# A change to a kernel

A Trainium2 kernel in raw Bass for eight cores. Each change is traced through the code before it is run; then its result is given, and at the end why.

## The reference

~~~python
import numpy as np
import jax
import jax.numpy as jnp
def _softmax(x, axis=-1):
    return jax.nn.softmax(x, axis=axis)
def _gelu(x):
    return jax.nn.gelu(x, approximate=True)
def _silu(x):
    return jax.nn.silu(x)
def _sigmoid(x):
    return jax.nn.sigmoid(x)
def _layernorm(x, axis=-1, eps=1e-05):
    m = jnp.mean(x, axis=axis, keepdims=True)
    v = jnp.var(x, axis=axis, keepdims=True)
    return (x - m) / jnp.sqrt(v + eps)
def _scatter_add(tgt, idx, src, axis=0):
    return tgt.at[idx].add(src)
def _segment_sum(src, seg, n):
    return jax.ops.segment_sum(src, seg, n)
kernel_name = 'mk_adj_resnorm_d1_adj_r2_dd10dc'
def setup_inputs(seed: int=0):
    np.random.seed(seed)
    _w = jnp.asarray
    def _rec_inputs():
        import jax
        import jax.numpy as jnp
        _gk = jax.random.key(seed)
        x = -0.0005207 + 1.001 * jax.random.normal(jax.random.fold_in(_gk, 1), (8192, 128), jnp.float32)
        _w = (1.0 + jnp.arange(8192, dtype=jnp.float32)) ** (-0.5)
        _w = _w / _w.mean()
        _pij = jnp.clip(0.00195312 * _w[:, None] * _w[None, :], 0.0, 1.0)
        _a = jax.random.uniform(jax.random.fold_in(_gk, 2), (8192, 8192)) < _pij
        _a = jnp.logical_or(_a, jnp.eye(8192, dtype=bool))
        _af = _a.astype(jnp.float32)
        _af = _af * jax.random.uniform(jax.random.fold_in(_gk, 3), (8192, 8192), jnp.float32, 0.05, 1)
        adj = _af
        return (x, adj)
    x, adj = _rec_inputs()
    def _L0_gnn_setup():
        import jax, jax.numpy as jnp
        import numpy as np
        ALPHA = 0.1
        N, F = (8192, 128)
        key = jax.random.key(seed)
        k1, k2, k3 = jax.random.split(key, 3)
        x = jax.random.normal(k1, (N, F), dtype=jnp.float32)
        adj = jax.random.uniform(k2, (N, N), dtype=jnp.float32)
        h = jax.random.normal(k3, (N, F), dtype=jnp.float32)
        return {'x': x, 'adj': adj, 'h': h}
    _L0_gnn_all = _L0_gnn_setup()
    _L0_gnn_in = {k: v for k, v in _L0_gnn_all.items() if k in ('h',)}
    del _L0_gnn_all
    return {'x': x, 'adj': adj, 'L0_gnn_h': _L0_gnn_in['h']}
def reference(x, adj, L0_gnn_h):
    import jax
    import jax.numpy as jnp
    def _L0_gnn_ref(x, adj, h):
        import jax, jax.numpy as jnp
        import numpy as np
        ALPHA = 0.1
        N, F = (8192, 128)
        return (1.0 - ALPHA) * (adj @ x) + ALPHA * h
    x = _layernorm(x + _L0_gnn_ref(x, adj, L0_gnn_h), axis=-1)
    return x
_drawn_inputs = setup_inputs
def setup_inputs(seed=0):
    import zlib
    import numpy as np
    out = dict(_drawn_inputs(seed))
    spreads = {}
    factors = {}
    for name, (base, spread) in spreads.items():
        noise = np.random.default_rng([zlib.crc32(name.encode()), seed]).standard_normal(out[name].shape)
        drawn = base * np.exp(spread * noise) if base else spread * noise
        out[name] = jnp.asarray(drawn.astype(out[name].dtype))
    for name, factor in factors.items():
        out[name] = (out[name] * factor).astype(out[name].dtype)
    return out
~~~

## The kernel

This version passes the check below. Lines that stand in the diff are not repeated here, as marked.

~~~python
from contextlib import ExitStack
import numpy as np
import concourse.bass as bass
from concourse import mybir
from concourse.alu_op_type import AluOpType as ALU
CORES = 8
P = 128
N = 8192
F = 128
C = 4
W = C * P
# ... lines 12 to 82 stand in the diff
        def sbuf(name, shape, dtype=fp32):
            return ctx.enter_context(nc.sbuf_tensor(name, shape, dtype))
        def psum(name):
            return ctx.enter_context(nc.psum_tensor(name, [P, W], fp32))
        def sem(name):
            return ctx.enter_context(nc.semaphore(name))
# ... lines 89 to 110 stand in the diff
        inverse = sbuf("inverse", [P, G, C])
        ratio = sbuf("ratio", [P, G, C])
# ... lines 113 to 421 stand in the diff
    x, adj, h = (np.asarray(a) for a in (x, adj, L0_gnn_h))
    adj_blocks = adj.reshape(CORES, G, P, C, T, P, C)
    x_tiles = x.reshape(T, P, C * F)
    h_blocks = h.reshape(CORES, G, P, C * F)
    arrays = []
# ... lines 427 to 439 stand in the diff
    args = [nc.dram_tensor(name, a.shape, fp32, kind="ExternalInput").ap() for name, a in arrays[0].items()]
    out = nc.dram_tensor("out", (P, G, C * F), fp32, kind="ExternalOutput").ap()
    build(nc, *args, out)
    results = run_bass_kernel_spmd(nc, arrays, core_ids=list(range(CORES))).results
    return np.concatenate([r["out"].transpose(1, 0, 2).reshape(G * W, F) for r in results])
~~~

## The check

Each version is built for the chip and then run in the instruction-level simulator with its race detector on. The run must end, and the outputs must be finite and agree with the reference within bounds. A version can fail by a data race, a semaphore race, a deadlock, NaN or inf, wrong values, a read of memory that it has not written, or a refusal by the build. The simulator fills memory that was never written with NaN and refuses most reads of bytes that still belong to an earlier tile. The race detector takes semaphore waits and drains, with what follows from them, as order. Queue order serves between TensorE's matmuls and transposes, except in the row-tile case below; on another engine it does not order a compute instruction's write after an earlier compute instruction's read, whatever the distance. It also counts as data races, when nothing orders them, two engines on one PSUM bank and 32-partition quadrant, reads included; two matmuls from different row tiles of one tiling mode into one bank and quadrant; and two Pool instructions in which different Q7 cores both read or both write the same 16 partitions, the cores being counted from each operand's start partition. A wait on an engine's compute instruction covers its earlier compute instructions. Most reads of SBUF or PSUM bytes last written under another tensor's name are refused, padding included.

## Change 1, to the kernel above

~~~diff
--- before.py
+++ after.py
@@ -12,71 +12,88 @@
 G = N // W // CORES
 T = N // W
 KS = N // P
-HALVES = 2
-PART = C // HALVES
+PART = C // 2
 HALF = PART * P
 ALPHA = 0.1
 KEEP = 1.0 - ALPHA
-EPS = 1e-5
-RAW_COLUMNS, HEAD_COLUMNS, REST_COLUMNS = 16384, 6144, 6144
-PAIRED = [1] * 3 + [2] * 14 + [1] * 14
-FIRST = [2] * 5 + [1] * 8
-HALF_FROM = 1 + sum(PAIRED)
-DIRECT = [KS - 2, KS - 1]
-HALF_SIZES = [[2] * 9, [2] * 7 + [1] * 2]
-ALL_ROWS = (0, C)
-ROWS_OF_HALF = [(0, PART), (PART, C)]
-def pieces_of(groups):
+EPS = 1e-5 / (KEEP * KEEP)
+RAW_COLUMNS, HEAD_COLUMNS, REST_COLUMNS = 16384, 7168, 7168
+OWN_SIZES = [C, C]
+LATE_FROM = 36
+LATE_SIZES = [8, 8, 8, 4]
+DIRECT_BLOCKS = LATE_SIZES[-1]
+DIRECT_FROM = KS - DIRECT_BLOCKS
+OWN = sum(OWN_SIZES)
+LATE = KS - LATE_FROM
+ALONE = [1, 1, 2, 2, 2]
+WITH_X = [2] * 14
+FIRST = [2] * 14
+LOW_HALF = [4] * 7
+HIGH_HALF = [4] * 5 + [2] + [1] * 2
+def pieces_of(gs, k, sizes, row, row_end):
     pieces = []
-    for gs, k, sizes, rows in groups:
-        for size in sizes:
-            pieces.append((gs, k, size, rows))
-            k += size
+    for size in sizes:
+        pieces.append((gs, k, size, row, row_end))
+        k += size
+    assert k in (OWN, LATE_FROM, DIRECT_FROM, KS)
     return pieces
-PIECES = pieces_of([((0,), 0, [1], ALL_ROWS), ((1,), 0, [1], ALL_ROWS), ((0, 1), 1, PAIRED, ALL_ROWS),
-                    ((0,), HALF_FROM, FIRST, ALL_ROWS)])
-BULK = len(PIECES)
-PIECES += pieces_of([((1,), HALF_FROM, sizes, rows) for sizes, rows in zip(HALF_SIZES, ROWS_OF_HALF)])
-OPENS_HALF = [BULK, BULK + len(HALF_SIZES[0])]
-END_OF_HALF = [BULK + len(HALF_SIZES[0]) - 1, len(PIECES) - 1]
-LAST_OF = [max(n for n in range(BULK) if g in PIECES[n][0]) for g in range(G)]
-assert HALF_FROM + sum(FIRST) == HALF_FROM + sum(HALF_SIZES[0]) == HALF_FROM + sum(HALF_SIZES[1]) + len(DIRECT) == KS
-def columns(piece):
-    gs, _, blocks, (row, row_end) = piece
-    return blocks * len(gs) * (row_end - row) * P
-ENDS = np.cumsum([columns(piece) for piece in PIECES]).tolist()
+PIECES = pieces_of((0, 1), 0, ALONE, 0, C)
+X_FROM = len(PIECES)
+PIECES += pieces_of((0, 1), OWN, WITH_X, 0, C)
+X_TO = len(PIECES)
+PIECES += pieces_of((0,), LATE_FROM, FIRST, 0, C)
+LOW = len(PIECES)
+PIECES += pieces_of((1,), LATE_FROM, LOW_HALF, 0, PART)
+HIGH = len(PIECES)
+PIECES += pieces_of((1,), LATE_FROM, HIGH_HALF, PART, C)
+LAST_OF = [LOW - 1, X_TO - 1]
+OPENS_HALF = [LOW, HIGH]
+END_OF_HALF = [HIGH - 1, len(PIECES) - 1]
+DIRECTS = [(2, DIRECT_FROM, 4), (3, DIRECT_FROM, 2), (3, DIRECT_FROM + 2, 2)]
+def x_columns(i):
+    return PIECES[i][2] * F if X_FROM <= i < X_TO else 0
+def columns(i):
+    gs, _, blocks, row, row_end = PIECES[i]
+    return x_columns(i) + blocks * len(gs) * (row_end - row) * P
+ENDS = np.cumsum([P * columns(i) for i in range(len(PIECES))]).tolist()
+DIRECT_ENDS = (ENDS[-1] + np.cumsum([P * P * blocks for _, _, blocks in DIRECTS])).tolist()
+OWN_BEFORE = {0: 0, 3: 1}
+LATE_BEFORE = {9: 0, 12: 1, 15: 2, 18: 3}
+H_BEFORE = 7
 LOADS = []
-for n, (gs, k, _, _) in enumerate(PIECES):
-    if 0 in gs and k % C == 0:
-        LOADS.append(("x", k // C))
+for n in range(len(PIECES)):
+    if n in OWN_BEFORE:
+        LOADS.append(("own", OWN_BEFORE[n]))
+    if n in LATE_BEFORE:
+        LOADS.append(("late", LATE_BEFORE[n]))
     LOADS.append(("adj", n))
-RINGED = len(LOADS)
-LOADS += [("direct", n) for n in range(len(DIRECT))]
 AT = {load: i for i, load in enumerate(LOADS)}
+RINGED = [load for load in LOADS if load[0] == "adj" or load[0] == "late" and load[1] < len(LATE_SIZES) - 1]
 def around(sizes, ring_columns):
     places, over, at = [], [], 0
     for size in sizes:
         if at + size > ring_columns:
             at = 0
         meets = [n for n, place in enumerate(places) if place.start < at + size and at < place.stop]
-        over.append(max(meets, default=-1) + 1)
+        over.append(max(meets, default=-1))
         places.append(slice(at, at + size))
         at += size
     return places, over
-LOAD_SIZES = [C * F if what == "x" else columns(PIECES[i]) for what, i in LOADS[:RINGED]]
-PIECE_SIZES = [columns(piece) for piece in PIECES]
-RAW_PLACE, RAW_NEEDS = around(LOAD_SIZES, RAW_COLUMNS)
-HEAD_PLACE, HEAD_NEEDS = around(PIECE_SIZES, HEAD_COLUMNS)
-REST_PLACE, REST_NEEDS = around(PIECE_SIZES, REST_COLUMNS)
-COPY_AFTER, TURN_AFTER, VAR_AFTER, HALF_STD_AFTER, NEWTON_AFTER, NEWTON_STEPS = 4, 5, 7, 10, 10, 4
-ROWS_T_AFTER, HALF_TURN_AFTER, HALF_VAR_AFTER, HALF_HALF_STD_AFTER, HALF_NEWTON_AFTER, CENTER_AFTER = 3, 4, 6, 8, 8, 6
+RAW_PLACE, RAW_OVER = around([columns(i) if what == "adj" else LATE_SIZES[i] * F for what, i in RINGED], RAW_COLUMNS)
+RAW_PLACE = dict(zip(RINGED, RAW_PLACE))
+RAW_NEEDS = {load: AT[RINGED[over]] + 1 if over >= 0 else 0 for load, over in zip(RINGED, RAW_OVER)}
+HEAD_PLACE, HEAD_OVER = around([columns(i) for i in range(len(PIECES))], HEAD_COLUMNS)
+REST_PLACE, REST_OVER = around([columns(i) for i in range(len(PIECES))], REST_COLUMNS)
+RESIDUAL_AT, LAY_AT = 9, 11
+COPY_AT = [LOW + 2, X_TO + 3]
+ROOT_AT = [LOW + 7, HIGH + 6]
+NORMALISE_AT = [LOW + 9, LOW + 10]
+VAR_AT = [LOW + 5, HIGH + 4]
+STD_AT = [LOW + 8, HIGH + 7]
+LAST_T_AT = HIGH + 2
+TURN_AT = [LOW + 4, HIGH + 3]
 UNITS = [(0, 0, C), (1, 0, PART), (1, PART, C)]
-BY_ACT = [C, 0, 1]
-RESIDUAL_AT = [5 + 3 * g for g in range(G)]
-SPLIT_AT = [at + 2 for at in RESIDUAL_AT]
-LAY_AT = [at + 3 for at in SPLIT_AT]
-DIRECT_COLUMNS = PART * P
-def build(nc, x, adj, h, out):
+def build(nc, adj, x_own, x_late, h, out):
     fp32, fp32r = mybir.dt.float32, mybir.dt.float32r
     ACT = mybir.ActivationFunctionType
     with ExitStack() as ctx:
@@ -89,22 +106,24 @@
         raw = sbuf("raw", [P, RAW_COLUMNS])
         head = sbuf("head", [P, HEAD_COLUMNS], fp32r)
         rest = sbuf("rest", [P, REST_COLUMNS], fp32r)
-        x_head = sbuf("x_head", [P, KS * F], fp32r)
-        x_rest = sbuf("x_rest", [P, KS * F], fp32r)
+        own = sbuf("own", [P, OWN * F])
+        own_head = sbuf("own_head", [P, OWN * F], fp32r)
+        own_rest = sbuf("own_rest", [P, OWN * F], fp32r)
+        late_head = sbuf("late_head", [P, LATE * F], fp32r)
+        late_rest = sbuf("late_rest", [P, LATE * F], fp32r)
+        last_x = sbuf("last_x", [P, DIRECT_BLOCKS * F])
+        direct = [sbuf(f"direct_{n}", [P, blocks * P]) for n, (_, _, blocks) in enumerate(DIRECTS)]
         identity = sbuf("identity", [P, P])
-        identity_r = sbuf("identity_r", [P, P], fp32r)
-        residual = sbuf("residual", [P, G, C * F])
-        residual_head = sbuf("residual_head", [P, G, C * F], fp32r)
-        residual_rest = sbuf("residual_rest", [P, G, C * F], fp32r)
+        lift = sbuf("lift", [P, P])
+        residual = sbuf("residual", [P, G * C * F])
         y_t = sbuf("y_t", [P, G, W])
         last_t = sbuf("last_t", [P, W])
-        direct = sbuf("direct", [P, len(DIRECT), DIRECT_COLUMNS])
-        x_direct = sbuf("x_direct", [P, len(DIRECT) * F])
-        centered = sbuf("centered", [P, G, C * F])
+        centered = sbuf("centered", [P, PART * F])
         normed = sbuf("normed", [P, G, C * F])
         stats = sbuf("stats", [P, G, C, 6])
         mean_var = sbuf("mean_var", [P, G, C, 2])
-        minus_mean = sbuf("minus_mean", [P, G, C])
+        minus_mean = sbuf("minus_mean", [P, 1])
+        shift = sbuf("shift", [P, G, C])
         eps_quarter = sbuf("eps_quarter", [P, 1])
         unused_root = sbuf("unused_root", [P, 1])
         half_std = sbuf("half_std", [P, G, C])
@@ -113,309 +132,323 @@
         std = sbuf("std", [P, G, C])
         rstd = sbuf("rstd", [P, G, C])
         acc = [psum(f"acc_{g}") for g in range(G)]
-        tail = [psum(f"tail_{part}") for part in range(HALVES)]
-        rows = [[psum(f"rows_{g}_{part}") for part in range(HALVES)] for g in range(G)]
+        tail = [psum(f"tail_{part}") for part in range(2)]
+        rows = [psum("rows_first"), psum("rows_low")]
+        rows_chunk = [psum("rows_2"), psum("rows_3")]
         landed = {load: sem(f"{load[0]}_landed_{load[1]}") for load in LOADS}
         h_landed = sem("h_landed")
+        direct_landed = [sem(f"direct_landed_{n}") for n in range(len(DIRECTS))]
         head_ready = sem("head_ready")
         rest_ready = sem("rest_ready")
         piece_used = sem("piece_used")
-        residual_steps = sem("residual_steps")
-        residual_head_ready = sem("residual_head_ready")
-        residual_rest_ready = sem("residual_rest_ready")
+        residual_ready = sem("residual_ready")
         y_t_ready = [sem(f"y_t_ready_{g}") for g in range(G)]
-        x_direct_ready = sem("x_direct_ready")
         last_t_ready = sem("last_t_ready")
-        rows_ready = [sem(f"rows_ready_{u}") for u in range(len(UNITS))]
+        rows_ready = [sem(f"rows_ready_{u}") for u in range(2)]
+        chunk_ready = [sem(f"chunk_ready_{c}") for c in range(PART, C)]
         stats_ready = sem("stats_ready")
-        var_ready = sem("var_ready")
+        var_ready = [sem(f"var_ready_{u}") for u in range(len(UNITS))]
         minus_mean_ready = sem("minus_mean_ready")
-        half_std_ready = sem("half_std_ready")
-        centered_ready = [sem(f"centered_ready_{u}") for u in range(len(UNITS))]
+        half_std_ready = [sem(f"half_std_ready_{u}") for u in range(len(UNITS))]
         std_steps = sem("std_steps")
-        rstd_ready = sem("rstd_ready")
-        normed_by_dve = [sem(f"normed_by_dve_{u}") for u in range(len(UNITS))]
+        rstd_ready = [sem(f"rstd_ready_{u}") for u in range(len(UNITS))]
+        shift_ready = [sem(f"shift_ready_{u}") for u in range(2)]
+        centered_by_act = sem("centered_by_act")
+        centered_by_dve = sem("centered_by_dve")
         normed_by_act = [sem(f"normed_by_act_{u}") for u in range(len(UNITS))]
+        normed_by_dve = sem("normed_by_dve")
         stored = sem("stored")
         zeroed = sem("zeroed")
+        lift_zeroed = sem("lift_zeroed")
         identity_ready = sem("identity_ready")
-        identity_r_ready = sem("identity_r_ready")
+        lift_ready = sem("lift_ready")
         eps_ready = sem("eps_ready")
         block = ctx.enter_context(nc.Block())
+        def late_columns(n):
+            start = sum(LATE_SIZES[:n]) * F
+            return slice(start, start + LATE_SIZES[n] * F)
+        def own_columns(n):
+            return slice(n * C * F, (n + 1) * C * F)
         def raw_of(load):
-            return raw[:, RAW_PLACE[AT[load]]]
+            what, n = load
+            if what == "own":
+                return own[:, own_columns(n)]
+            if load not in RAW_PLACE:
+                return last_x[:, :]
+            return raw[:, RAW_PLACE[load]]
         def head_of(load):
-            what, i = load
-            return x_head[:, i * C * F:(i + 1) * C * F] if what == "x" else head[:, HEAD_PLACE[i]]
+            what, n = load
+            if what == "own":
+                return own_head[:, own_columns(n)]
+            return late_head[:, late_columns(n)] if what == "late" else head[:, HEAD_PLACE[n]]
         def rest_of(load):
-            what, i = load
-            return x_rest[:, i * C * F:(i + 1) * C * F] if what == "x" else rest[:, REST_PLACE[i]]
+            what, n = load
+            if what == "own":
+                return own_rest[:, own_columns(n)]
+            return late_rest[:, late_columns(n)] if what == "late" else rest[:, REST_PLACE[n]]
         def rows_of(g, c):
-            return rows[g][c // PART][:, c % PART * F:(c % PART + 1) * F]
+            if g == 1 and c >= PART:
+                return rows_chunk[c - PART][:, 0:F]
+            return rows[g][:, c * F:(c + 1) * F]
         def chunks_of(u):
-            g, low, high = UNITS[u]
-            return slice(low, high)
-        def by_dve(u):
-            g, low, high = UNITS[u]
-            return range(low, high - BY_ACT[u])
-        def by_act(u):
-            g, low, high = UNITS[u]
-            return range(high - BY_ACT[u], high)
+            return slice(UNITS[u][1], UNITS[u][2])
         @block.sync
         def _(sp):
-            for load in LOADS[:RINGED]:
-                what, i = load
-                if RAW_NEEDS[AT[load]]:
-                    sp.wait_ge(rest_ready, RAW_NEEDS[AT[load]])
-                if what == "x":
-                    source = x[i]
+            for load in LOADS:
+                what, n = load
+                if load in RAW_NEEDS and RAW_NEEDS[load]:
+                    sp.wait_ge(rest_ready, RAW_NEEDS[load])
+                if what == "own":
+                    source = x_own[:, own_columns(n)]
+                elif what == "late":
+                    source = x_late[:, late_columns(n)]
                 else:
-                    source = adj[P * (ENDS[i] - columns(PIECES[i])):P * ENDS[i]].rearrange("(p w) -> p w", p=P)
+                    source = adj[ENDS[n] - P * columns(n):ENDS[n]].rearrange("(p w) -> p w", p=P)
                 sp.dma_start(raw_of(load), source).then_inc(landed[load], 16)
-                if load == ("adj", 3):
-                    sp.dma_start(residual[:, :, :], h).then_inc(h_landed, 16)
-            for n in range(len(DIRECT)):
-                start = P * (ENDS[-1] + n * DIRECT_COLUMNS)
-                source = adj[start:start + P * DIRECT_COLUMNS].rearrange("(p w) -> p w", p=P)
-                sp.dma_start(direct[:, n, :], source).then_inc(landed["direct", n], 16)
-            for u, (g, low, high) in enumerate(UNITS):
-                if len(by_dve(u)):
-                    sp.wait_ge(normed_by_dve[u], 1)
-                if len(by_act(u)):
-                    sp.wait_ge(normed_by_act[u], 1)
+                if load == ("adj", H_BEFORE - 1):
+                    sp.dma_start(residual[:, :], h).then_inc(h_landed, 16)
+            for n, (_, _, blocks) in enumerate(DIRECTS):
+                source = adj[DIRECT_ENDS[n] - P * P * blocks:DIRECT_ENDS[n]].rearrange("(p w) -> p w", p=P)
+                sp.dma_start(direct[n][:, :], source).then_inc(direct_landed[n], 16)
+            for u in range(2):
+                g, low, high = UNITS[u]
+                sp.wait_ge(normed_by_act[u], 1)
                 sp.dma_start(out[:, g, low * F:high * F], normed[:, g, low * F:high * F]).then_inc(stored, 16)
+            sp.wait_ge(normed_by_act[2], 1)
+            sp.wait_ge(normed_by_dve, 1)
+            sp.dma_start(out[:, 1, PART * F:C * F], normed[:, 1, PART * F:C * F]).then_inc(stored, 16)
             sp.wait_ge(stored, 16 * len(UNITS))
         @block.gpsimd
         def _(pool):
             nc.gpsimd.memset(eps_quarter[:, :], EPS / 4).then_inc(eps_ready, 1)
             nc.gpsimd.memset(identity[:, :], 0.0).then_inc(zeroed, 1)
+            nc.gpsimd.memset(lift[:, :], 0.0).then_inc(lift_zeroed, 1)
             pool.wait_ge(zeroed, 1)
             nc.gpsimd.affine_select(out=identity[:, :], in_=identity[:, :], compare_op=ALU.not_equal,
                                     fill=1.0, base=0, pattern=[[-1, P]],
                                     channel_multiplier=1).then_inc(identity_ready, 1)
+            pool.wait_ge(lift_zeroed, 1)
+            nc.gpsimd.affine_select(out=lift[:, :], in_=lift[:, :], compare_op=ALU.not_equal,
+                                    fill=1.0 / KEEP, base=0, pattern=[[-1, P]],
+                                    channel_multiplier=1).then_inc(lift_ready, 1)
         @block.scalar
         def _(act):
             def copy_acc(g):
                 act.wait_ge(piece_used, LAST_OF[g] + 1)
-                nc.scalar.activation(y_t[:, g, :], acc[g][:, :], ACT.Copy, scale=KEEP).then_inc(y_t_ready[g], 1)
+                nc.scalar.copy(y_t[:, g, :], acc[g][:, :]).then_inc(y_t_ready[g], 1)
             def make_half_std(u):
                 g = UNITS[u][0]
-                act.wait_ge(var_ready, u + 1)
+                act.wait_ge(var_ready[u], 1)
                 nc.scalar.activation(half_std[:, g, chunks_of(u)], mean_var[:, g, chunks_of(u), 1], ACT.Sqrt,
-                                     scale=0.25, bias=eps_quarter[:, :]).then_inc(half_std_ready, 1)
-            def center(u, c):
+                                     scale=0.25, bias=eps_quarter[:, :]).then_inc(half_std_ready[u], 1)
+            def normalise(u, low, high):
                 g = UNITS[u][0]
-                act.wait_ge(minus_mean_ready, u + 1)
-                nc.scalar.activation(centered[:, g, c * F:(c + 1) * F], rows_of(g, c), ACT.Identity,
-                                     bias=minus_mean[:, g, c:c + 1]).then_inc(centered_ready[u], 1)
-            def scale(u):
-                g = UNITS[u][0]
-                act.wait_ge(centered_ready[u], len(by_act(u)))
-                act.wait_ge(rstd_ready, u + 1)
-                for c in by_act(u):
-                    last = nc.scalar.activation(normed[:, g, c * F:(c + 1) * F], centered[:, g, c * F:(c + 1) * F],
-                                                ACT.Copy, scale=rstd[:, g, c:c + 1])
-                last.then_inc(normed_by_act[u], 1)
-            def split_residual(g):
-                act.wait_ge(residual_steps, 2 * (g + 1))
-                nc.scalar.copy(residual_head[:, g, :], residual[:, g, :]).then_inc(residual_head_ready, 1)
+                act.wait_ge(shift_ready[u], 1)
+                for c in range(low, high):
+                    last = nc.scalar.activation(normed[:, g, c * F:(c + 1) * F], rows_of(g, c), ACT.Identity,
+                                                scale=rstd[:, g, c:c + 1], bias=shift[:, g, c:c + 1])
+                if high == UNITS[u][2]:
+                    last.then_inc(normed_by_act[u], 1)
             act.wait_ge(eps_ready, 1)
             nc.scalar.activation(unused_root[:, :], eps_quarter[:, :], ACT.Sqrt)
-            act.wait_ge(identity_ready, 1)
-            nc.scalar.copy(identity_r[:, :], identity[:, :]).then_inc(identity_r_ready, 1)
-            for load in LOADS[:RINGED]:
+            for load in LOADS:
                 what, i = load
                 if what == "adj":
                     for g in range(G):
-                        if i == SPLIT_AT[g]:
-                            split_residual(g)
-                        if i == LAST_OF[g] + COPY_AFTER:
+                        if i == COPY_AT[g]:
                             copy_acc(g)
-                    if i == LAST_OF[0] + HALF_STD_AFTER:
-                        make_half_std(0)
-                    if i == END_OF_HALF[0] + HALF_HALF_STD_AFTER:
-                        make_half_std(1)
-                    if i >= END_OF_HALF[0] + CENTER_AFTER:
-                        center(0, i - END_OF_HALF[0] - CENTER_AFTER)
+                    for u in range(2):
+                        if i == ROOT_AT[u]:
+                            make_half_std(u)
+                    if i in NORMALISE_AT:
+                        at = NORMALISE_AT.index(i) * PART
+                        normalise(0, at, at + PART)
                 act.wait_ge(landed[load], 16)
-                if what == "adj" and HEAD_NEEDS[i]:
-                    act.wait_ge(piece_used, HEAD_NEEDS[i])
+                if what == "adj" and HEAD_OVER[i] >= 0:
+                    act.wait_ge(piece_used, HEAD_OVER[i] + 1)
                 nc.scalar.copy(head_of(load), raw_of(load)).then_inc(head_ready, 1)
-            scale(0)
+            normalise(1, 0, PART)
+            act.wait_ge(minus_mean_ready, 1)
+            nc.scalar.activation(centered[:, 0:F], rows_of(1, PART), ACT.Identity,
+                                 bias=minus_mean[:, :]).then_inc(centered_by_act, 1)
             make_half_std(2)
-            for c in by_act(2):
-                center(2, c)
-            scale(2)
+            act.wait_ge(centered_by_act, 1)
+            act.wait_ge(rstd_ready[2], 1)
+            nc.scalar.activation(normed[:, 1, PART * F:(PART + 1) * F], centered[:, 0:F], ACT.Copy,
+                                 scale=rstd[:, 1, PART:PART + 1]).then_inc(normed_by_act[2], 1)
         @block.vector
         def _(dve):
-            def make_residual(g):
-                own = slice(g * C * F, (g + 1) * C * F)
+            def make_residual():
                 dve.wait_ge(h_landed, 16)
-                dve.wait_ge(rest_ready, AT["x", g] + 1)
-                nc.vector.scalar_tensor_tensor(out=residual[:, g, :], in0=residual[:, g, :], scalar=ALPHA,
-                                               in1=x_rest[:, own].bitcast(fp32), op0=ALU.mult,
-                                               op1=ALU.add).then_inc(residual_steps, 1)
-                dve.wait_ge(residual_steps, 2 * g + 1)
-                nc.vector.tensor_tensor(residual[:, g, :], residual[:, g, :], x_head[:, own].bitcast(fp32),
-                                        ALU.add).then_inc(residual_steps, 1)
-            def split_residual(g):
-                dve.wait_ge(residual_head_ready, g + 1)
-                nc.vector.tensor_tensor(residual_rest[:, g, :], residual[:, g, :],
-                                        residual_head[:, g, :].bitcast(fp32),
-                                        ALU.subtract).then_inc(residual_rest_ready, 1)
-            def make_rows_t(part):
+                nc.vector.scalar_tensor_tensor(out=residual[:, :], in0=residual[:, :], scalar=ALPHA, in1=own[:, :],
+                                               op0=ALU.mult, op1=ALU.add).then_inc(residual_ready, 1)
+            def make_last_t(part):
                 half = slice(part * HALF, (part + 1) * HALF)
                 dve.wait_ge(y_t_ready[1], 1)
                 dve.wait_ge(piece_used, END_OF_HALF[part] + 1)
-                nc.vector.scalar_tensor_tensor(out=last_t[:, half], in0=tail[part][:, 0:HALF], scalar=KEEP,
-                                               in1=y_t[:, 1, half], op0=ALU.mult, op1=ALU.add).then_inc(last_t_ready, 1)
-            def make_var(u):
+                nc.vector.tensor_tensor(last_t[:, half], tail[part][:, 0:HALF], y_t[:, 1, half],
+                                        ALU.add).then_inc(last_t_ready, 1)
+            def make_stats(g, c):
+                nc.vector.bn_stats(stats[:, g, c, :], rows_of(g, c)).then_inc(stats_ready, 1)
+            def make_var(g, c):
+                dve.wait_ge(stats_ready, C * g + c + 1)
+                return nc.vector.bn_aggr(mean_var[:, g, c, :], stats[:, g, c, :])
+            def make_unit_var(u):
                 g, low, high = UNITS[u]
-                dve.wait_ge(rows_ready[u], (high - low) // PART)
+                dve.wait_ge(rows_ready[u], 1)
                 for c in range(low, high):
-                    nc.vector.bn_stats(stats[:, g, c, :], rows_of(g, c)).then_inc(stats_ready, 1)
+                    make_stats(g, c)
                 for c in range(low, high):
-                    dve.wait_ge(stats_ready, C * g + c + 1)
-                    last = nc.vector.bn_aggr(mean_var[:, g, c, :], stats[:, g, c, :])
-                last.then_inc(var_ready, 1)
-                dve.wait_ge(var_ready, u + 1)
-                nc.vector.tensor_scalar(minus_mean[:, g, chunks_of(u)], mean_var[:, g, chunks_of(u), 0], -1.0, None,
-                                        ALU.mult).then_inc(minus_mean_ready, 1)
-            def newton(u, step):
-                g, own = UNITS[u][0], chunks_of(u)
-                if step == 0:
-                    dve.wait_ge(half_std_ready, u + 1)
-                    nc.vector.reciprocal(inverse[:, g, own], half_std[:, g, own]).then_inc(std_steps, 1)
-                if step == 1:
-                    dve.wait_ge(std_steps, 3 * u + 1)
-                    nc.vector.scalar_tensor_tensor(out=ratio[:, g, own], in0=mean_var[:, g, own, 1], scalar=EPS,
-                                                   in1=inverse[:, g, own], op0=ALU.add,
-                                                   op1=ALU.mult).then_inc(std_steps, 1)
-                if step == 2:
-                    dve.wait_ge(std_steps, 3 * u + 2)
-                    nc.vector.scalar_tensor_tensor(out=std[:, g, own], in0=ratio[:, g, own], scalar=0.25,
-                                                   in1=half_std[:, g, own], op0=ALU.mult,
-                                                   op1=ALU.add).then_inc(std_steps, 1)
-                if step == 3:
-                    dve.wait_ge(std_steps, 3 * u + 3)
-                    nc.vector.reciprocal(rstd[:, g, own], std[:, g, own]).then_inc(rstd_ready, 1)
-            def make_normed(u):
-                g = UNITS[u][0]
-                dve.wait_ge(rstd_ready, u + 1)
-                if len(by_act(u)):
-                    dve.wait_ge(centered_ready[u], len(by_act(u)))
-                for c in by_dve(u):
-                    last = nc.vector.tensor_scalar(normed[:, g, c * F:(c + 1) * F], rows_of(g, c),
-                                                   mean_var[:, g, c, 0:1], rstd[:, g, c:c + 1],
-                                                   ALU.subtract, ALU.mult)
-                last.then_inc(normed_by_dve[u], 1)
-            for load in LOADS[:RINGED]:
+                    last = make_var(g, c)
+                last.then_inc(var_ready[u], 1)
+            def make_rstd(u):
+                g, own_chunks = UNITS[u][0], chunks_of(u)
+                dve.wait_ge(half_std_ready[u], 1)
+                nc.vector.reciprocal(inverse[:, g, own_chunks], half_std[:, g, own_chunks]).then_inc(std_steps, 1)
+                dve.wait_ge(std_steps, 3 * u + 1)
+                nc.vector.scalar_tensor_tensor(out=ratio[:, g, own_chunks], in0=mean_var[:, g, own_chunks, 1],
+                                               scalar=EPS, in1=inverse[:, g, own_chunks], op0=ALU.add,
+                                               op1=ALU.mult).then_inc(std_steps, 1)
+                dve.wait_ge(std_steps, 3 * u + 2)
+                nc.vector.scalar_tensor_tensor(out=std[:, g, own_chunks], in0=ratio[:, g, own_chunks], scalar=0.25,
+                                               in1=half_std[:, g, own_chunks], op0=ALU.mult,
+                                               op1=ALU.add).then_inc(std_steps, 1)
+                dve.wait_ge(std_steps, 3 * u + 3)
+                nc.vector.reciprocal(rstd[:, g, own_chunks], std[:, g, own_chunks]).then_inc(rstd_ready[u], 1)
+            def make_shift(u):
+                g, own_chunks = UNITS[u][0], chunks_of(u)
+                dve.wait_ge(rstd_ready[u], 1)
+                nc.vector.scalar_tensor_tensor(out=shift[:, g, own_chunks], in0=mean_var[:, g, own_chunks, 0],
+                                               scalar=-1.0, in1=rstd[:, g, own_chunks], op0=ALU.mult,
+                                               op1=ALU.mult).then_inc(shift_ready[u], 1)
+            for load in LOADS:
                 what, i = load
                 if what == "adj":
-                    for g in range(G):
-                        if i == RESIDUAL_AT[g]:
-                            make_residual(g)
-                        if i == SPLIT_AT[g] + 1:
-                            split_residual(g)
-                    if i == LAST_OF[0] + VAR_AFTER:
-                        make_var(0)
-                    if 0 <= i - LAST_OF[0] - NEWTON_AFTER < NEWTON_STEPS:
-                        newton(0, i - LAST_OF[0] - NEWTON_AFTER)
-                    if i == END_OF_HALF[0] + ROWS_T_AFTER:
-                        make_rows_t(0)
-                    if i == END_OF_HALF[0] + HALF_VAR_AFTER:
-                        make_var(1)
-                    if i >= END_OF_HALF[0] + HALF_NEWTON_AFTER:
-                        newton(1, i - END_OF_HALF[0] - HALF_NEWTON_AFTER)
+                    if i == RESIDUAL_AT:
+                        make_residual()
+                    if i == LAST_T_AT:
+                        make_last_t(0)
+                    for u in range(2):
+                        if i == VAR_AT[u]:
+                            make_unit_var(u)
+                        if i == STD_AT[u]:
+                            make_rstd(u)
+                            make_shift(u)
                 dve.wait_ge(landed[load], 16)
-                if load == ("x", DIRECT[0] // C):
-                    nc.vector.tensor_scalar(x_direct[:, :], raw_of(load)[:, DIRECT[0] % C * F:], KEEP, None,
-                                            ALU.mult).then_inc(x_direct_ready, 1)
                 dve.wait_ge(head_ready, AT[load] + 1)
-                if what == "adj" and REST_NEEDS[i]:
-                    dve.wait_ge(piece_used, REST_NEEDS[i])
+                if what == "adj" and REST_OVER[i] >= 0:
+                    dve.wait_ge(piece_used, REST_OVER[i] + 1)
                 nc.vector.tensor_tensor(rest_of(load), raw_of(load), head_of(load).bitcast(fp32),
                                         ALU.subtract).then_inc(rest_ready, 1)
-            make_rows_t(1)
-            for step in range(END_OF_HALF[1] + 1 - END_OF_HALF[0] - HALF_NEWTON_AFTER, NEWTON_STEPS):
-                newton(1, step)
-            make_normed(1)
-            make_var(2)
-            for step in range(NEWTON_STEPS):
-                newton(2, step)
-            make_normed(2)
+            make_last_t(1)
+            dve.wait_ge(chunk_ready[0], 1)
+            make_stats(1, PART)
+            make_var(1, PART).then_inc(var_ready[2], 1)
+            dve.wait_ge(var_ready[2], 1)
+            nc.vector.tensor_scalar(minus_mean[:, :], mean_var[:, 1, PART, 0:1], -1.0, None,
+                                    ALU.mult).then_inc(minus_mean_ready, 1)
+            dve.wait_ge(chunk_ready[1], 1)
+            make_stats(1, PART + 1)
+            make_var(1, PART + 1).then_inc(var_ready[2], 1)
+            dve.wait_ge(var_ready[2], 2)
+            nc.vector.tensor_scalar(centered[:, F:2 * F], rows_of(1, PART + 1), mean_var[:, 1, PART + 1, 0:1], None,
+                                    ALU.subtract).then_inc(centered_by_dve, 1)
+            make_rstd(2)
+            dve.wait_ge(centered_by_dve, 1)
+            dve.wait_ge(rstd_ready[2], 1)
+            nc.vector.tensor_scalar(normed[:, 1, (PART + 1) * F:C * F], centered[:, F:2 * F], rstd[:, 1, C - 1:C], None,
+                                    ALU.mult).then_inc(normed_by_dve, 1)
         @block.tensor
         def _(pe):
             def sums(i):
-                gs, _, _, (row, row_end) = PIECES[i]
-                if i < BULK:
+                gs, _, _, _, _ = PIECES[i]
+                if i < LOW:
                     return [(acc[g][:, :], slice(n * W, (n + 1) * W), i == LAST_OF[g]) for n, g in enumerate(gs)]
-                return [(tail[row // PART][:, 0:HALF], slice(0, HALF), i in END_OF_HALF)]
-            def multiply(i, x_parts, moving):
-                _, first, blocks, _ = PIECES[i]
-                width = columns(PIECES[i]) // blocks
-                opens = first == 0 or i in OPENS_HALF
-                for j in range(blocks):
-                    for x_part in x_parts:
-                        for bank, cols, closes in sums(i):
-                            last = nc.tensor.matmul(
-                                bank, x_part[:, (first + j) * F:(first + j + 1) * F],
-                                moving[:, j * width + cols.start:j * width + cols.stop],
-                                start=(opens and j == 0 and len(x_parts) == 2 and x_part is x_head),
-                                stop=(closes and j == blocks - 1 and len(x_parts) == 1))
+                return [(tail[i >= HIGH][:, 0:HALF], slice(0, HALF), i in END_OF_HALF)]
+            def weights(i, k, stays_own, stays_late, ring, place):
+                if k < OWN:
+                    return stays_own[:, k * F:(k + 1) * F]
+                if k >= LATE_FROM:
+                    return stays_late[:, (k - LATE_FROM) * F:(k - LATE_FROM + 1) * F]
+                at = place.start + (k - PIECES[i][1]) * F
+                return ring[:, at:at + F]
+            def x_head(i, k):
+                return weights(i, k, own_head, late_head, head, HEAD_PLACE[i])
+            def x_rest(i, k):
+                return weights(i, k, own_rest, late_rest, rest, REST_PLACE[i])
+            def multiply(i, j, x_part, ring, place, opens=False, closes=False):
+                _, first, blocks, _, _ = PIECES[i]
+                at = place.start + x_columns(i) + j * ((columns(i) - x_columns(i)) // blocks)
+                for bank, cols, ends in sums(i):
+                    last = nc.tensor.matmul(bank, x_part(i, first + j), ring[:, at + cols.start:at + cols.stop],
+                                            start=opens, stop=closes and ends)
                 return last
             def multiply_heads(i):
-                gs, first, _, _ = PIECES[i]
+                gs, first, blocks, _, _ = PIECES[i]
                 pe.wait_ge(head_ready, AT["adj", i] + 1)
-                if 0 in gs and first % C == 0:
-                    pe.wait_ge(rest_ready, AT["x", first // C] + 1)
-                multiply(i, (x_head, x_rest), head[:, HEAD_PLACE[i]])
+                if i < X_FROM:
+                    pe.wait_ge(rest_ready, AT["own", first // C] + 1)
+                if X_TO <= i < LOW:
+                    tile = (first + blocks - 1 - LATE_FROM) // LATE_SIZES[0]
+                    pe.wait_ge(rest_ready, AT["late", tile] + 1)
+                for j in range(blocks):
+                    multiply(i, j, x_head, head, HEAD_PLACE[i], opens=(j == 0 and (i == 0 or i in OPENS_HALF)))
+                    if not x_columns(i):
+                        multiply(i, j, x_rest, head, HEAD_PLACE[i])
             def multiply_rests(i):
+                blocks = PIECES[i][2]
                 pe.wait_ge(rest_ready, AT["adj", i] + 1)
-                last = multiply(i, (x_head,), rest[:, REST_PLACE[i]])
+                for j in range(blocks):
+                    if x_columns(i):
+                        multiply(i, j, x_rest, head, HEAD_PLACE[i])
+                    last = multiply(i, j, x_head, rest, REST_PLACE[i], closes=(j == blocks - 1))
                 last.then_inc(piece_used, 1)
-            def lay_residual(g):
-                if g == 0:
-                    pe.wait_ge(identity_r_ready, 1)
-                pe.wait_ge(residual_head_ready, g + 1)
-                pe.wait_ge(residual_rest_ready, g + 1)
-                for part in range(HALVES):
-                    half = slice(part * PART * F, (part + 1) * PART * F)
-                    nc.tensor.matmul(rows[g][part][:, 0:PART * F], identity_r[:, :], residual_head[:, g, half],
+            def lay_residual():
+                pe.wait_ge(lift_ready, 1)
+                pe.wait_ge(residual_ready, 1)
+                nc.tensor.matmul(rows[0][:, :], lift[:, :], residual[:, 0:C * F], start=True, stop=False)
+                nc.tensor.matmul(rows[1][:, 0:PART * F], lift[:, :], residual[:, C * F:(C + PART) * F],
+                                 start=True, stop=False)
+                for c in range(PART, C):
+                    nc.tensor.matmul(rows_of(1, c), lift[:, :], residual[:, (C + c) * F:(C + c + 1) * F],
                                      start=True, stop=False)
-                    nc.tensor.matmul(rows[g][part][:, 0:PART * F], identity_r[:, :], residual_rest[:, g, half],
-                                     start=False, stop=False)
-            def turn(u, source):
-                g, low, high = UNITS[u]
-                for c in range(low, high):
-                    last = nc.tensor.matmul(rows_of(g, c), source[:, c * P:(c + 1) * P], identity[:, :],
-                                            start=False, stop=(c % PART == PART - 1), is_transpose=True)
-                    if c % PART == PART - 1:
-                        last.then_inc(rows_ready[u], 1)
+            def turn(g, c, source, closes):
+                return nc.tensor.matmul(rows_of(g, c), source[:, c * P:(c + 1) * P], identity[:, :],
+                                        start=False, stop=closes, is_transpose=True)
             def multiply_direct(n):
-                pe.wait_ge(landed["direct", n], 16)
-                for c in range(PART, C):
-                    nc.tensor.matmul(rows_of(1, c), direct[:, n, (c - PART) * P:(c - PART + 1) * P],
-                                     x_direct[:, n * F:(n + 1) * F], start=False, stop=False)
+                c, first, blocks = DIRECTS[n]
+                pe.wait_ge(direct_landed[n], 16)
+                for j in range(blocks):
+                    at = first + j - DIRECT_FROM
+                    last = nc.tensor.matmul(rows_of(1, c), direct[n][:, j * P:(j + 1) * P],
+                                            last_x[:, at * F:(at + 1) * F], start=False,
+                                            stop=(n == len(DIRECTS) - 1 and j == blocks - 1))
+                return last
             pe.wait_ge(identity_ready, 1)
             for i in range(len(PIECES)):
-                if i == LAST_OF[0] + TURN_AFTER:
+                if i == TURN_AT[0]:
                     pe.wait_ge(y_t_ready[0], 1)
-                    turn(0, y_t[:, 0, :])
-                if i == END_OF_HALF[0] + HALF_TURN_AFTER:
+                    for c in range(C):
+                        last = turn(0, c, y_t[:, 0, :], c == C - 1)
+                    last.then_inc(rows_ready[0], 1)
+                if i == TURN_AT[1]:
                     pe.wait_ge(last_t_ready, 1)
-                    turn(1, last_t)
+                    for c in range(PART):
+                        last = turn(1, c, last_t, c == PART - 1)
+                    last.then_inc(rows_ready[1], 1)
                 multiply_heads(i)
                 if i > 0:
                     multiply_rests(i - 1)
-                if i in LAY_AT:
-                    lay_residual(LAY_AT.index(i))
-            pe.wait_ge(x_direct_ready, 1)
+                if i == LAY_AT:
+                    lay_residual()
+            pe.wait_ge(landed["late", len(LATE_SIZES) - 1], 16)
+            multiply_rests(len(PIECES) - 1)
             multiply_direct(0)
-            multiply_rests(len(PIECES) - 1)
+            pe.wait_ge(last_t_ready, 2)
+            turn(1, PART, last_t, True).then_inc(chunk_ready[0], 1)
+            turn(1, PART + 1, last_t, False)
             multiply_direct(1)
-            pe.wait_ge(last_t_ready, HALVES)
-            turn(2, last_t)
+            multiply_direct(2).then_inc(chunk_ready[1], 1)
 def kernel(x, adj, L0_gnn_h):
     import concourse.bacc as bacc
     from concourse.bass_utils import run_bass_kernel_spmd
@@ -427,13 +460,19 @@
     for core in range(CORES):
         order = [(core * G + t) % T for t in range(T)]
         turned = adj_blocks[core][:, :, :, order].transpose(3, 5, 4, 0, 2, 1).reshape(KS, P, G, C, P)
-        pieces = [turned[k:k + blocks, :, gs[0]:gs[-1] + 1, row:row_end].transpose(1, 0, 2, 3, 4).ravel()
-                  for gs, k, blocks, (row, row_end) in PIECES]
-        pieces += [turned[k, :, 1, PART:C].ravel() for k in DIRECT]
+        x_blocks = x_tiles[order].reshape(T, P, C, F).transpose(1, 0, 2, 3).reshape(P, KS, F)
+        pieces = []
+        for i, (gs, k, blocks, row, row_end) in enumerate(PIECES):
+            parts = [turned[k:k + blocks, :, gs[0]:gs[-1] + 1, row:row_end].transpose(1, 0, 2, 3, 4).reshape(P, -1)]
+            if x_columns(i):
+                parts.insert(0, x_blocks[:, k:k + blocks].reshape(P, -1))
+            pieces.append(np.concatenate(parts, axis=1).ravel())
+        pieces += [turned[k:k + blocks, :, 1, c].transpose(1, 0, 2).ravel() for c, k, blocks in DIRECTS]
         arrays.append({
-            "x": np.ascontiguousarray(x_tiles[order]),
             "adj": np.concatenate(pieces),
-            "h": np.ascontiguousarray(h_blocks[core].transpose(1, 0, 2)),
+            "x_own": np.ascontiguousarray(x_blocks[:, :OWN].reshape(P, -1)),
+            "x_late": np.ascontiguousarray(x_blocks[:, LATE_FROM:].reshape(P, -1)),
+            "h": np.ascontiguousarray(h_blocks[core].transpose(1, 0, 2).reshape(P, -1)),
         })
     nc = bacc.Bacc("TRN2", target_bir_lowering=False, num_devices=1)
     fp32 = mybir.dt.float32
~~~

### Trace

1. The hunks, in the diff's order.
   - Constants: EPS is divided by KEEP². PIECES are rebuilt with x blocks packed into some of them. `around` now returns indices, and the schedule slots are new.
   - Buffers: `own`, `own_head`, `own_rest`, `late_head`, `late_rest`, `last_x`, `direct_n`, `lift` and `shift` are added. `residual` becomes flat, and `centered` shrinks to two chunks. Banks `rows_first`, `rows_low`, `rows_2` and `rows_3` replace the four rows banks.
   - Semaphores: `var_ready`, `half_std_ready` and `rstd_ready` become lists per unit. `chunk_ready`, `shift_ready`, `centered_by_act` and `centered_by_dve` are new.
   - Sync: loads, direct DMAs and stores. Pool: `lift`. Scalar: `normalise` and a new ending. Vector: residual, variance, shift and a new ending. Tensor: weights taken from the rings, residual laid through `lift`, fp32 direct products.
   - Host: packing of adj, `x_own`, `x_late` and h.

2. Sizes. G=2, T=16, KS=64, OWN=8, LATE=28. Pieces 0-4 cover k 0-7, pieces 5-18 k 8-35, pieces 19-32 k 36-63 for g=0, pieces 33-39 the low half to 64, and pieces 40-47 the high half to 60. So LOW=33, HIGH=40, LAST_OF=[32,18], END_OF_HALF=[39,47]. The assert in `pieces_of` meets 8, 36, 64, 64 and 60. The dictionary order adj, x_own, x_late, h matches `build(nc, adj, x_own, x_late, h, out)`.

3. Space. raw takes 65536 bytes, head and rest 57344, the own trio 12288, the late pair 28672, `last_x` and the directs 6144, the two identities 1024, and residual, y_t, last_t, centered and normed 15360. That is 186368 plus under 1 KiB of small tiles, below about 208 KiB. PSUM is 2+2+2+2 = 8 banks, the whole count.

4. Do the rings overwrite live data? Raw: adj 0-7 end at column 15104, so adj 8 goes to 0-2304 over adj 0, 1 and 2. Its need is AT[adj 2]+1 = 4 on `rest_ready`. The DVE subtract waits for the ACT copy, so both raw readers have finished. Head: pieces 0-3 reach 6144 and piece 4 goes to 0-2048 over 1. Piece 5 takes 2048-4352 over 3, and piece 7 takes 0-2304 over 5. Piece 18 ends at 6912 and piece 19 returns to 0 over 16; piece 47 is over 38. `act.wait_ge(piece_used, HEAD_OVER[i] + 1)` needs rests(over), which follow heads(over+1), and over+1 < i in each case. No cycle closes here. Weights in the ring are covered too: the `piece_used` increment sits on the last matmul of the piece.

5. Are weights and layout right? A packed piece holds 256 x columns, then two blocks of 1024. The moving start is `place.start + x_columns(i) + j * 1024`, and the host inserts x first. Own pieces wait for `AT["own", first // C]`; 0, 1, 2 give tile 0 and 4, 6 give tile 1. For pieces 19-32, `(first + 1 - 36) // 8` runs from 0 to 3. `start` is set at piece 0 for both acc banks and at 33 and 40 for the tails, and x_rest never opens a bank. Layout closes.

6. Does the scaling hold? Rows hold adj@x plus (x + 0.1h)/0.9, so the variance is divided by 0.81, as EPS is. Order puts the core's two tiles first, so `own` matches h in (g, c). `lift` is zeroed, awaited and filled. `make_residual` follows DVE's own landed waits for both own tiles. Direct blocks 60-63 line up with `last_x`, which is late tile 3.

7. Could the schedule slots deadlock? ACT copies acc_1 at 22 after `piece_used` 19, and acc_0 at 35 after 33. PE turns g=0 at 37, DVE takes variances at 38, ACT the root at 40, DVE rstd and shift at 41, ACT normalises at 42 and 43. For the low half: last_t at 42 (needs 40), turn at 43, variances at 44, root at 46, rstd at 47. Each wait names work placed at an earlier slot, so the chain drains.

8. PSUM banks in the ending. `turn(1, PART, ...)` closes rows_2 and raises `chunk_ready[0]`, while the later turn and directs go to rows_3. ACT's centering reads rows_2 after `minus_mean_ready`, which is raised after DVE's `bn_stats` there. No two engines share a bank unordered.

9. Is unit 2's variance complete when ACT takes the root? DVE runs `make_var(1, PART).then_inc(var_ready[2], 1)`, giving 1. It then makes `minus_mean`, waits `chunk_ready[1]`, and runs `make_var(1, PART + 1).then_inc(var_ready[2], 1)`, giving 2. ACT's `make_half_std(2)` has `act.wait_ge(var_ready[u], 1)` and reads `mean_var[:, g, chunks_of(u), 1]` with chunks 2 and 3. Units 0 and 1 raise their semaphore once, after the last chunk, so a value of 1 suffices there. For unit 2 it covers chunk 2 only.

10. Does another wait order it? Before the root ACT waits `shift_ready[1]` and `minus_mean_ready` 1, both raised before DVE's chunk 3 work. `centered_by_act` is ACT's own increment, and `rstd_ready[2]` comes afterwards. DVE does not wait on ACT's unit 2 root before the second `bn_aggr`. The read of `mean_var[:, 1, 3, 1]` and the DVE write of it are therefore unordered in both directions.

11. What does the read meet? Nothing writes that element earlier. Chunk 3 must first pass one turn, four direct fp32 matmuls, `bn_stats` and `bn_aggr`. ACT needs only the chunk 2 statistics, `minus_mean` and one activation, so the read probably comes first and finds the NaN fill. `half_std`, `std` and `rstd` of chunk 3 would then be NaN, and so would its quarter of the second group. The missing order exists on every schedule; the NaN depends on timing.

12. The remaining counts close. `stats_ready` reaches 7 and 8 for chunks 2 and 3; `std_steps` for unit 2 runs 7, 8, 9. The stores wait for ACT and DVE, and `stored` reaches 48.

13. Weighing: the one fault found is the root of unit 2 waiting for 1 where the chunk 3 variance brings 2. The unordered ACT read against the DVE write to `mean_var` is certain; a NaN from the same read is the likely companion. The forecast is a data race, with NaN as the alternative report.

Verdict before the run: it fails with a data race (chance of passing: 4 in 100).

### Result

The version read memory that it had not written, or went out of bounds.

~~~text
RuntimeError: Attempt to read data for sbuf tensor mean_var (id: 26) accessed memory that's partially uninitialized
~~~

## Trying a fix

Steps 9 to 11 already found this fault: `mean_var` in the message is what the unit 2 root reads. `act.wait_ge(var_ready[u], 1)` covers chunk 2, while chunk 3 brings 2. The repair must make ACT wait for 2 in unit 2 alone.

~~~diff
--- before.py
+++ after.py
@@ -239,5 +239,5 @@
             def make_half_std(u):
                 g = UNITS[u][0]
-                act.wait_ge(var_ready[u], 1)
+                act.wait_ge(var_ready[u], 2 if u == 2 else 1)
                 nc.scalar.activation(half_std[:, g, chunks_of(u)], mean_var[:, g, chunks_of(u), 1], ACT.Sqrt,
                                      scale=0.25, bias=eps_quarter[:, :]).then_inc(half_std_ready[u], 1)
~~~

The count of 2 is raised by the second `bn_aggr`, so both chunks of `mean_var` are written before the root reads them. Units 0 and 1 raise 1 and keep that count. DVE reaches 2 after `chunk_ready[1]` from PE and waits for nothing that ACT does after the root, so no cycle arises. No space changes. What remains is a fault in the ending or a value error that the early stop hid. Chance of passing: 91 in 100.

The patched version passed the check.

The run confirms that unit 2's root met unwritten data because its wait was one short; the patched version was not run on a chip. The patch cures the fault and keeps the change. Another place to mend is the root itself, split by chunk, with chunk 2's part waiting for 1 and chunk 3's for 2.

## Why change 1 failed

The rule is the check's, that most reads of unwritten memory are refused, ACT's read of `mean_var` here among them; the miscounted wait comes from the code. Before the change `make_var` raised the semaphore once per unit, after the last chunk, and the root waited for `u + 1`, so its count covered every chunk that it read.

On a chip (not run) the same early read would take stale bytes for chunk 3, since the Trainium skill states that engines run unsynchronised except through semaphores. `half_std`, and so `rstd`, of chunk 3 would likely be wrong.

The trace in hindsight. Steps 9 and 10 found the cause. Step 11 went wrong in naming the consequence: "the read probably comes first and finds the NaN fill". It took the unwritten bytes to travel on as NaN, and step 13 then ranked the data race first, with the NaN as "the likely companion". Neither weighed a refusal at the read itself, although the check lists "a read of memory that it has not written" as its own failure. Step 11 had already established that nothing writes that element earlier and that Scalar's path to the read is the shorter one, which together point to that refusal.

The race that step 10 describes is real in the code, but the message does not report it.

The patched version passed with the one wait changed, so the check met no second fault behind it, and the trace had named none. Steps 7, 8 and 12, on the slots, the banks of the ending and the remaining counts, hold.

To carry over. When a unit's results are split into several increments on one semaphore, recount every wait on it against the last part that it reads. If the early read meets bytes that nothing wrote before, forecast the refused read ahead of the race.
